# Sparse attention over 32 stored keys, feed-forward block and two layer normalizations

A Trainium2 kernel in raw Bass, and a series of changes to it. Each change is traced through the code, then its result is given.

The kernel handles 128 tiles of 128 rows as a software pipeline: every engine walks the same numbered slots, and the `LAG_` constants say how many slots after loading a tile reaches each stage. TensorE transposes a tile and forms its scores from float32r high and low parts. The sparse probabilities come from threshold steps, with a check and an exact `sort_tile` on VectorE for tiles that are still open. TensorE then transposes the probabilities per group of four tiles, and the output product, a first normalization, a hinge-based feed-forward stage and a second normalization follow, with the last tiles finished by separate ending functions. All order between engines comes from counting semaphores, mostly one increment per tile or per group, and eight PSUM banks are shared by hand between the stages.

## The inputs

The reference program's inputs, by name, type and shape:

~~~text
L0_attn_query: float32 [16, 1024, 512]
L0_attn_key_param: float32 [1, 32, 512]
L0_attn_Wq: float32 [512, 512]
L0_attn_bq: float32 [512]
L0_attn_Wk: float32 [512, 512]
L0_attn_bk: float32 [512]
L0_attn_Wv: float32 [512, 512]
L0_attn_bv: float32 [512]
L0_attn_Wo: float32 [512, 512]
L0_attn_bo: float32 [512]
L0_ffn_Win: float32 [512, 64]
L0_ffn_bin_: float32 [64]
L0_ffn_W1: float32 [64, 16]
L0_ffn_b1: float32 [64, 16]
L0_ffn_W2: float32 [64, 16]
L0_ffn_b2: float32 [64]
L0_ffn_Wout: float32 [64, 512]
L0_ffn_bout: float32 [512]
~~~

## The kernel

This version passes the check below. Parts that the changes do not touch are left out, as marked.

~~~python
from contextlib import ExitStack
import concourse.bass as bass
from concourse import mybir
F32 = mybir.dt.float32
F32R = mybir.dt.float32r
BF16 = mybir.dt.bfloat16
I32 = mybir.dt.int32
ALU = mybir.AluOpType
ACT = mybir.ActivationFunctionType
AX = mybir.AxisListType
P = 128
GROUP = 4
UNROLL = 16
LOWEST = -3.0e38
EPS = 1e-5
LAG_X = 0
LAG_SCORE = 1
LAG_SIDE = 2
LAG_STEP = 3
LAG_COUNT = 4
LAG_CHECK = 8
LAG_PROB = 9
LAG_G = 22
LAG_XB = 22
LAG_WO = 23
LAG_NORM1 = 24
LAG_Y = 25
LAG_YT = 26
LAG_S = 27
LAG_HINGE = 30
LAG_SPLIT = 34
LAG_OUT = 34
LAG_NORM2 = 35
LAG_FINAL = 36
FILL = 3
def build_kernel(nc, query, key_param, Wq, bq, Wk, bk, Wv, bv, Wo, bo,
                 Win, bin_, W1, b1, W2, b2, Wout, bout, out):
    B, L, D = query.shape
    S = key_param.shape[1]
    M, INNER = W1.shape
    HD = Wq.shape[1]
    E = 32
    H = HD // E
    C = D // P
    TILES = B * L // P
    KH = M * INNER // P
    HPC = P // S
    SCALE = 1.0 / float(E) ** 0.5
    TOP = 8
    assert D == HD == H * S == 512 and E == S == 32 and M * 2 == P and TILES % UNROLL == 0
    HALF = L // H
# ... lines 52 to 55 left out
    with ExitStack() as ctx:
        def sb(name, shape, dt=F32):
            return ctx.enter_context(nc.sbuf_tensor(name, shape, dt))
        def sem(name):
            return ctx.enter_context(nc.semaphore(name))
        XR, YR, OR, UR, HR = 4, 16, 4, 8, 2
        GR, STAGES = 2, 2
# ... lines 63 to 113 left out
        G_dram = nc.dram_tensor("G_of_heads", [H, P, C * D], F32, kind="Internal").ap()
# ... lines 115 to 137 left out
        END = 12
# ... lines 139 to 152 left out
        bq_c = sb("bq_c", [P, C])
        kpT = o_sb[:, 0, 0:C * S].rearrange("p (c n) -> p c n", c=C)
        keysT4 = o_sb[:, 1, :].rearrange("p (c n) -> p c n", c=C)
        banks = [ctx.enter_context(nc.psum_tensor(f"bank{i}", [P, 512], F32)) for i in range(8)]
        xT_ps, z_ps, uT_ps, o_ps, ys_ps, f_ps = (
            banks[0], [banks[1], banks[2]], banks[3], [banks[4], banks[5]], banks[6], banks[7])
        G_ps = banks[4:8]
        s_x = [sem(f"s_x{i}") for i in range(XR)]
        s_store = [sem(f"s_store{i}") for i in range(OR)]
        s_xT, s_xhi, s_xlo = sem("s_xT"), sem("s_xhi"), sem("s_xlo")
        s_score, s_top, s_cum, s_cand, s_tau = sem("s_score"), sem("s_top"), sem("s_cum"), sem("s_cand"), sem("s_tau")
        s_u1, s_above, s_side, s_sums, s_sumc, s_twice, s_inv, s_step = (
            sem("s_u1"), sem("s_above"), sem("s_side"), sem("s_sums"), sem("s_sumc"), sem("s_twice"),
            sem("s_inv"), sem("s_step"))
        s_count2 = sem("s_count2")
        s_differs, s_opens, s_checked = (
            sem("s_differs"), sem("s_opens"), sem("s_checked"))
        s_u, s_uT, s_p, s_o = sem("s_u"), sem("s_uT"), sem("s_p"), sem("s_o")
        s_V, s_Vc = sem("s_V"), sem("s_Vc")
        s_vT, s_vTc, s_Gmm, s_Gev = sem("s_vT"), sem("s_vTc"), sem("s_Gmm"), sem("s_Gev")
        s_Gst = [sem(f"s_Gst{r}") for r in range(STAGES)]
        s_G = [sem(f"s_G{r}") for r in range(GR)]
        s_xr = [sem(f"s_xr{i}") for i in range(YR)]
        s_r1, s_mean1, s_var1, s_ve1, s_rstd1, s_shift1 = (
            sem("s_r1"), sem("s_mean1"), sem("s_var1"), sem("s_ve1"), sem("s_rstd1"), sem("s_shift1"))
        s_y, s_yT, s_yTc, s_s = sem("s_y"), sem("s_yT"), sem("s_yTc"), sem("s_s")
        s_sc = sem("s_sc")
        s_hinge, s_acc = sem("s_hinge"), sem("s_acc")
        s_high, s_ones = sem("s_high"), sem("s_ones")
        s_upper, s_both, s_hi, s_lo = sem("s_upper"), sem("s_both"), sem("s_hi"), sem("s_lo")
        s_f, s_r2, s_mean2, s_var2 = sem("s_f"), sem("s_r2"), sem("s_mean2"), sem("s_var2")
        s_foldc, s_folds = sem("s_foldc"), sem("s_folds")
# ... lines 185 to 194 left out
        SLOTS = TILES + LAG_WO
        def slots(eng, slot, count=SLOTS):
            for n in range(count):
                slot(n // UNROLL, n % UNROLL)
        def in_range(turn, j, lag):
            return not isinstance(turn, int) or 0 <= turn * UNROLL + j - lag < TILES
        def pool_steps(turn, j):
            return isinstance(turn, int) and turn * UNROLL + j < LAG_WO
        def vector_finishes(turn, j):
            return turn * UNROLL + j >= TILES + FILL
        LAST = TILES - GROUP
        ENDING = (LAST - GROUP, LAST)
        FIRST_END = SLOTS - LAG_NORM2
        ON_VECTOR = LAST - 6 * GROUP
        ALONE_S = TILES - LAG_YT
        ALONE_F = TILES + UNROLL - LAG_OUT
        def s_place(i):
            return xT_ps if i >= ALONE_S else ys_ps
        def f_place(i):
            if i >= LAST - 2 * GROUP:
                return (f_ps, uT_ps, o_ps[0], o_ps[1])[i % GROUP]
            return uT_ps if i >= ALONE_F and i % 2 else f_ps
        FINAL_P = list(range(FIRST_END - 1, FIRST_END + 6))
        FINAL_V = [FIRST_END + 6, FIRST_END + 8, FIRST_END + 10]
        FINAL_A = [FIRST_END + 7, FIRST_END + 9, FIRST_END + 11]
        SQUARE_V = list(range(FIRST_END, FIRST_END + 6))
        SQUARE_A = list(range(FIRST_END + 6, TILES))
        def end_col(i):
            return slice(i - FIRST_END, i - FIRST_END + 1)
        def pair_cols(n):
            return slice(2 * n, 2 * n + 2)
# ... lines 226 to 238 left out
        SUMS = ENDING[0] // GROUP * KH
        def end_sums(g):
            return z_ps[g][0:M, :]
        def hinges(turn, j, half):
            n = turn * UNROLL + j - LAG_HINGE
            lead, q = n - n % GROUP, n % GROUP
            return [(lead, 2 * q + half)] if 0 <= lead < ENDING[0] else []
        def split_lead(turn, j):
            n = turn * UNROLL + j - LAG_SPLIT
            return n if 0 <= n < ENDING[0] and n % GROUP == 0 else None
        def split_of(lead):
            return end_split[ENDING.index(lead)] if lead in ENDING else (split[:], second[:])
        def so_far(turn, j, lag):
            n = turn * UNROLL + j - lag + 1
            return min(max(n, 0), TILES) if isinstance(n, int) else n
        def pair_place(turn, i):
            return (turn + i // UNROLL) % 2 * (H * C * P)
        def turns_of(turn, j, lag, ring):
            return turn * (UNROLL // ring) + (j - lag) // ring
        def batches(turn, j, half):
            lead = j - LAG_PROB
            if lead % GROUP < 2 and in_range(turn, j, LAG_PROB):
                yield lead - lead % GROUP, 2 * (lead % GROUP) + half
        def u_of(i):
            return u_sb[:, i // GROUP % 2, :, i % GROUP, :]
        def spread(row):
            return row.unsqueeze(2).broadcast_to([P, H, S])
        def by_head(row):
            return row.rearrange("p (h s) -> p h s", h=H)
        PIECES = H * C
        FIRST_UNIT = 5
        def pieces(turn, j):
            unit = turn * UNROLL + j - FIRST_UNIT
            return range(HPC * unit, HPC * unit + HPC) if 0 <= unit < PIECES // HPC else range(0)
        def piece(k):
            return k // (HPC * C), k // HPC % C, k % HPC
        def group_of(turn, i):
            return turn * (UNROLL // GROUP) + i // GROUP
        KEY_LOADS, Q_LOADS, WLOADS = 3, 2, 18
        FILLS = 14 + S
        CONSTS = FILLS + 4
        @block.sync
        def _(sp):
            loads = [
                (kp_sb, key_param[0]),
                (Wk_sb, Wk.rearrange("(c p) n -> p c n", p=P)),
                (bk_c[:], bk.rearrange("(c p) -> p c", p=P)),
                (Wq_sb, Wq.rearrange("(c p) n -> p c n", p=P)),
                (bq_c[:], bq.rearrange("(c p) -> p c", p=P)),
                (Wv_sb, Wv.rearrange("(c p) n -> p c n", p=P)),
                (bv_row, bv.rearrange("(a d) -> a d", a=1)),
                (Wo_sb, Wo.rearrange("(c p) n -> p c n", p=P)),
                (bo_row[:], bo.rearrange("(a d) -> a d", a=1)),
                (bout_row, bout.rearrange("(a d) -> a d", a=1)),
                (b2c[0:M, :], b2.rearrange("(m a) -> m a", a=1)),
# ... lines 294 to 312 left out
            LAG_STORE = LAG_FINAL + 2
            def slot(turn, j):
                base = turn * UNROLL
                if in_range(turn, j, 0) and base + j >= XR:
                    tile = x_tiles[turn, j]
                    sp.wait_ge(s_xT, base + j - XR + 1)
                    sp.dma_start(x_sb[:, j % XR, :], tile).then_inc(s_x[j % XR], 16)
                for k in pieces(turn, j - 2):
# ... lines 321 to 371 left out
        def _(pool):
# ... lines 373 to 399 left out
            def mean(t0, par, s_rows, total, s_mean, minus_mean, shift_sq, s_shift):
                if not isinstance(t0, int) or t0 >= 3:
                    pool.wait_ge(s_shift, t0 - 2)
                pool.wait_ge(s_rows, t0)
                nc.gpsimd.tensor_tensor(shift_sq[:, par:par + 1], total[:, par:par + 1], per_row_sq[:],
                                        ALU.mult).then_inc(s_mean, 1)
                nc.gpsimd.tensor_tensor(minus_mean[:, par:par + 1], total[:, par:par + 1], per_row[:],
                                        ALU.mult).then_inc(s_mean, 1)
# ... lines 408 to 421 left out
            def fold(s_in, t1, row, s_out):
                halves = by_head(row[:]).rearrange("p h (a s) -> p h a s", a=2)
                pool.wait_ge(s_in, t1)
                nc.gpsimd.tensor_tensor(halves[:, :, 0, :], halves[:, :, 0, :], halves[:, :, 1, :],
                                        ALU.add).then_inc(s_out, 1)
            def slot(turn, j):
                base = turn * UNROLL
                if in_range(turn, j, LAG_Y):
                    i = j - LAG_Y
                    norm(base + i + 1, i % 2, s_var1, var1, s_ve1, ve1, s_mean1, minus_mean1, s_rstd1, rstd1,
                         s_shift1, shift1, s_y)
                if in_range(turn, j, LAG_FINAL):
                    i = j - LAG_FINAL
                    norm(base + i + 1, i % 2, s_var2, var2, s_ve2, ve2, s_mean2, minus_mean2, s_rstd2, rstd2,
                         s_shift2, shift2, s_final)
                if base + j == TILES + LAG_SCORE:
                    pool.wait_ge(s_score, TILES)
                    for _, high in end_split:
                        nc.gpsimd.memset(high.bitcast(F32), 1.0).then_inc(s_ones, 1)
                if base + j == TILES + UNROLL:
                    nc.gpsimd.tensor_tensor(both_halves[:], ident[:, 0:M], ident[:, M:P], ALU.add).then_inc(s_halves, 1)
                    pool.wait_ge(s_halves, 1)
                    pool.wait_ge(s_p, TILES)
                    nc.gpsimd.tensor_tensor(w2_rows, both_halves[:].unsqueeze(1).broadcast_to([P, KH, M]),
                                            w2c[:].unsqueeze(2).broadcast_to([P, KH, M]), ALU.mult).then_inc(s_w2rows, 1)
                lead = split_lead(turn, j)
                if lead is not None and lead < ON_VECTOR:
                    pool.wait_ge(s_upper, lead // GROUP + 1)
                    nc.gpsimd.tensor_tensor(both[0:M, :], acc[0:M, :], both[0:M, :], ALU.add).then_inc(s_both, 1)
                    pool.wait_ge(s_hi, lead // GROUP + 1)
                    nc.gpsimd.tensor_tensor(split[M:P, :], both[0:M, :], split[0:M, :].bitcast(F32),
                                            ALU.subtract).then_inc(s_lo, 1)
                    pool.wait_ge(s_lo, lead // GROUP + 1)
                if in_range(turn, j, LAG_NORM1):
                    i = j - LAG_NORM1
                    mean(base + i + 1, i % 2, s_r1, sum1, s_mean1, minus_mean1, shift_sq1, s_shift1)
                if in_range(turn, j, LAG_NORM2):
                    i = j - LAG_NORM2
                    mean(base + i + 1, i % 2, s_r2, sum2, s_mean2, minus_mean2, shift_sq2, s_shift2)
# ... lines 461 to 472 left out
            def norm1(i):
                norm(i + 1, i % 2, s_var1, var1, s_ve1, ve1, s_mean1, minus_mean1, s_rstd1, rstd1, s_shift1, shift1, s_y)
            def mean_pair(n):
                cols = pair_cols(n)
                pool.wait_ge(s_r2, FIRST_END + 2 * n + 2)
                nc.gpsimd.tensor_tensor(shift_sq_end[:, cols], sum_end[:, cols], per_row_sq[:].broadcast_to([P, 2]),
                                        ALU.mult).then_inc(s_mean_end, 1)
                nc.gpsimd.tensor_tensor(minus_mean_end[:, cols], sum_end[:, cols], per_row[:].broadcast_to([P, 2]),
                                        ALU.mult).then_inc(s_mean_end, 1)
# ... lines 482 to 522 left out
        STEPS = ([("kpT", c) for c in range(C)] + [("keysT", c) for c in range(C)]
                 + [("WqT", c) for c in range(C)] + [("c", 0)] + [("A", c) for c in range(C)])
        def step_bank(n):
            return banks[4] if n == len(STEPS) - 1 else banks[n % 8]
        def done(name):
            return max(i for i, (n, _) in enumerate(STEPS) if n == name) + 1
        @block.tensor
        def _(pe):
            pe.wait_ge(s_wkeys, 16 * KEY_LOADS)
            pe.wait_ge(s_const, CONSTS)
            for n, (name, c) in enumerate(STEPS):
# ... lines 534 to 555 left out
                else:
                    if c == 0:
                        pe.wait_ge(s_sev, done("WqT"))
                    for k in range(C):
                        mm = nc.tensor.matmul(ps[:, k * P:(k + 1) * P], WqT[:, k, here], K_blk[:, k, :],
                                              start=True, stop=True)
                mm.then_inc(s_smm, 1)
            def three_pass(ps, hi, lo, w_hi, w_lo, start):
                for c in range(C):
                    nc.tensor.matmul(ps[:], hi[:, c, :], w_hi[:, c, :], start=start and c == 0, stop=False)
                    nc.tensor.matmul(ps[:], hi[:, c, :], w_lo[:, c, :], start=False, stop=False)
                    mm = nc.tensor.matmul(ps[:], lo[:, c, :], w_hi[:, c, :], start=False, stop=(c == C - 1))
                return mm
            def units_t(turn, j):
                base = turn * UNROLL
                i = j - LAG_YT
                pe.wait_ge(s_y, base + i + 1)
                if base + i >= 1:
                    pe.wait_ge(s_yTc, base + i)
                    if s_place(base + i - 1) is ys_ps:
                        pe.wait_ge(s_sc, base + i)
                for c in range(C):
                    mm = nc.tensor.transpose(ys_ps[:, c * P:(c + 1) * P], y_sb[:, i % YR, c * P:(c + 1) * P],
                                             ident[:])
                mm.then_inc(s_yT, 1)
            def units(turn, j):
# ... lines 582 to 585 left out
                if base + i == ALONE_S:
                    pe.wait_ge(s_xhi, TILES)
                    pe.wait_ge(s_xlo, TILES)
                elif base + i > ALONE_S:
# ... lines 590 to 594 left out
            def feed_forward(turn, j):
                base = turn * UNROLL
                i = j - LAG_OUT
                if i % GROUP == 0:
                    pe.wait_ge(s_lo, group_of(turn, i) + 1)
                    pe.wait_ge(s_high, group_of(turn, i) + 1)
                    if isinstance(turn, int) and base + i == 0:
                        pe.wait_ge(s_ready, C + 2)
                        pe.wait_ge(s_c, 5)
                if LAST - 2 * GROUP + 2 <= base + i < ENDING[0]:
# ... lines 605 to 609 left out
                if base + i == ALONE_F + 1:
                    pe.wait_ge(s_p, TILES)
                here = slice(i % GROUP * P, (i % GROUP + 1) * P)
                f, (parts, high) = f_place(base + i), split_of(base + i - i % GROUP)
                nc.tensor.matmul(f[:], parts[:, here], Wout_hi[:], start=True, stop=False)
                nc.tensor.matmul(f[:], high[:, here], Wout_lo[:], start=False, stop=True).then_inc(s_f, 1)
            def probabilities(turn, j, half):
                for lead, b in batches(turn, j, half):
                    base = turn * UNROLL
                    if b == 0:
                        pe.wait_ge(s_checked, group_of(turn, lead) + 1)
                    if not isinstance(turn, int) or base + lead + b >= 1:
                        pe.wait_ge(s_p, base + lead + b)
                    for a in range(HPC):
                        mm = nc.tensor.transpose(
                            uT_ps[:, a * P:(a + 1) * P],
                            u_sb[:, lead // GROUP % 2, HPC * b + a].rearrange("p g s -> p (g s)"), ident[:])
                    mm.then_inc(s_uT, 1)
            def slot(turn, j):
                base = turn * UNROLL
                if in_range(turn, j, LAG_SCORE):
                    i = j - LAG_SCORE
                    if base + i == 0:
                        pe.wait_ge(s_ready, C)
                        pe.wait_ge(s_c, 2)
                    pe.wait_ge(s_xhi, base + i + 1)
                    pe.wait_ge(s_xlo, base + i + 1)
                    if not isinstance(turn, int) or base + i >= 2:
                        pe.wait_ge(s_u1, base + i - 1)
                    z = z_ps[i % 2]
                    nc.tensor.matmul(z[:], pick_c[:], bias_rows[:], start=True, stop=False)
                    three_pass(z, xT_hi, xT_lo, A_hi, A_lo, start=False).then_inc(s_score, 1)
                lead = j - LAG_CHECK
                if lead % GROUP == 0 and in_range(turn, j, LAG_CHECK):
                    pe.wait_ge(s_differs, group_of(turn, lead) + 1)
                    if not isinstance(turn, int) or base + lead > 0:
                        pe.wait_ge(s_p, base + lead)
                    nc.tensor.matmul(uT_ps[0:1, 0:GROUP], ones_col[:], differs[:], start=True,
                                     stop=True).then_inc(s_opens, 1)
                if in_range(turn, j, LAG_X):
                    i = j - LAG_X
                    pe.wait_ge(s_x[i % XR], 16 * (turns_of(turn, j, LAG_X, XR) + 1))
                    if not isinstance(turn, int) or base + i >= 1:
                        pe.wait_ge(s_xhi, base + i)
                        pe.wait_ge(s_xlo, base + i)
                    for c in range(C):
                        mm = nc.tensor.transpose(xT_ps[:, c * P:(c + 1) * P], x_sb[:, i % XR, c * P:(c + 1) * P],
                                                 ident[:])
                    mm.then_inc(s_xT, 1)
                if in_range(turn, j, LAG_YT):
                    units_t(turn, j)
                probabilities(turn, j, 0)
                if in_range(turn, j, LAG_WO):
                    i = j - LAG_WO
                    if i % UNROLL == 0:
                        pe.wait_ge(s_p, base + i + UNROLL)
                    if isinstance(turn, int) and base + i == 0:
                        pe.wait_ge(s_Gev, PIECES)
# ... lines 668 to 707 left out
            def unit_sum(g, k):
                pe.wait_ge(s_hinge, SUMS + g * KH + k + 1)
                nc.tensor.matmul(end_sums(g), w2_rows[:, k, :], hinge[:, k % HR, :], start=(k == 1),
                                 stop=(k == KH - 1)).then_inc(s_kmm, 1)
            def add_acc(g):
                pe.wait_ge(s_acc, SUMS + (g + 1) * KH // 2)
                nc.tensor.matmul(end_sums(g), both_halves[:], acc[:], start=False, stop=False)
            def at(i, lag):
                return 0, i + lag
# ... lines 717 to 746 left out
        def _(act):
            for n, (name, c) in enumerate(STEPS):
                ps = step_bank(n)
                act.wait_ge(s_smm, n + 1)
                if name == "kpT":
                    nc.scalar.copy(kpT[:, c, :], ps[:, 0:S]).then_inc(s_sev, 1)
                elif name == "keysT":
                    nc.scalar.activation(keysT4[:, c, :].rearrange("p (a s) -> p a s", a=HPC),
                                         ps[:, 0:S].unsqueeze(1).broadcast_to([P, HPC, S]), ACT.Identity,
                                         bias=bk_c[:, c:c + 1]).then_inc(s_sev, 1)
                elif name == "WqT":
                    nc.scalar.copy(WqT[:, c, :], ps[:]).then_inc(s_sev, 1)
                elif name == "c":
                    nc.scalar.mul(c_full, ps[0:1, :], SCALE).then_inc(s_sev, 1)
                else:
                    nc.scalar.mul(A_hi[:, c, :], ps[:], SCALE).then_inc(s_sev, 1)
            def probabilities(turn, j, half):
                for lead, b in batches(turn, j, half):
                    base = turn * UNROLL
                    jc, h0 = (lead // GROUP) % C, HPC * b
                    act.wait_ge(s_uT, base + lead + b + 1)
                    if not isinstance(turn, int) or base + lead >= 2 * UNROLL:
                        act.wait_ge(s_o, base + (lead - lead % UNROLL) - 2 * UNROLL + h0 + HPC)
                    place = pT[:, bass.ds(pair_place(turn, lead) + h0 * C * P, HPC * C * P)]
                    nc.scalar.activation(place.rearrange("p (a c n) -> p a c n", a=HPC, c=C)[:, :, jc, :],
                                         uT_ps[:].rearrange("p (a n) -> p a n", a=HPC),
                                         ACT.Relu).then_inc(s_p, 1)
            def square(turn, j, lag, s_mean, s_before, n_before, shift_sq, s_ve, var, s_var):
                i = j - lag
                t0 = turn * UNROLL + i + 1
                act.wait_ge(s_mean, 2 * t0)
                if not isinstance(t0, int) or t0 >= 3:
                    act.wait_ge(s_ve, t0 - 2)
                if not isinstance(n_before, int) or n_before > 0:
                    act.wait_ge(s_before, n_before)
                nc.scalar.activation(unread[:], y_sb[:, i % YR, :], ACT.Square,
                                     bias=shift_sq[:, i % 2:i % 2 + 1], scale=1.0 / D ** 0.5,
                                     accum_out=var[:, i % 2:i % 2 + 1]).then_inc(s_var, 1)
            def copy_s(i):
                act.wait_ge(s_s, i + 1)
                if i >= 2 * GROUP:
                    act.wait_ge(s_hinge, (i // GROUP - 1) * KH)
                nc.scalar.activation(s_sb[:, i // GROUP % 2, i % GROUP * P:(i % GROUP + 1) * P], s_place(i)[:, 0:P],
                                     ACT.Identity, bias=bin_sb[:]).then_inc(s_sc, 1)
            def copy_yT(i):
                act.wait_ge(s_yT, i + 1)
                if i >= 1:
                    act.wait_ge(s_s, i)
                nc.scalar.copy(yT[:].rearrange("p c n -> p (c n)"), ys_ps[:]).then_inc(s_yTc, 1)
            def make_hinge(turn, j, half):
                for lead, k in hinges(turn, j, half):
                    g = lead // GROUP
                    if k == 0:
                        act.wait_ge(s_sc, lead + GROUP)
                    if lead > 0 or k >= HR:
                        act.wait_ge(s_acc, g * KH + k - HR + 1)
                    nc.scalar.activation(hinge[:, k % HR, :], s_sb[:, g % 2, :], ACT.Relu,
                                         bias=b1c[:, k:k + 1], scale=w1c[:, k:k + 1]).then_inc(s_hinge, 1)
            def slot(turn, j):
# ... lines 806 to 809 left out
                if lead is not None:
                    act.wait_ge(s_acc, (lead // GROUP + 1) * KH)
                    if lead > 0:
                        act.wait_ge(s_lo, lead // GROUP)
                        act.wait_ge(s_high, lead // GROUP)
                    nc.scalar.copy(both[0:M, :], acc[M:P, :]).then_inc(s_upper, 1)
                if in_range(turn, j, LAG_COUNT):
                    i = j - LAG_COUNT
                    act.wait_ge(s_u, base + i + 1)
                    if (not isinstance(turn, int) or base + i >= UR) and i % GROUP == 0:
                        act.wait_ge(s_differs, group_of(turn, i) - 1)
                    if not isinstance(turn, int) or base + i >= 1:
                        act.wait_ge(s_count2, base + i)
# ... lines 823 to 843 left out
                if lead is not None:
                    act.wait_ge(s_both, lead // GROUP + 1)
                    if lead > 0:
                        act.wait_ge(s_f, lead)
                    nc.scalar.copy(split_of(lead)[0][0:M, :], both[0:M, :]).then_inc(s_hi, 1)
                    nc.scalar.copy(split_of(lead)[1][0:M, :], both[0:M, :]).then_inc(s_high, 1)
                if in_range(turn, j, LAG_X):
                    i = j - LAG_X
                    act.wait_ge(s_xT, base + i + 1)
                    if not isinstance(turn, int) or base + i >= 1:
                        act.wait_ge(s_score, base + i)
                    nc.scalar.copy(xT_hi[:].rearrange("p c n -> p (c n)"), xT_ps[:]).then_inc(s_xhi, 1)
                if in_range(turn, j, LAG_YT):
                    copy_yT(base + j - LAG_YT)
                probabilities(turn, j, 0)
                if in_range(turn, j, LAG_SIDE):
# ... lines 860 to 864 left out
                    if (not isinstance(turn, int) or base + i >= UR) and i % GROUP == 0:
                        act.wait_ge(s_differs, group_of(turn, i) - 1)
                    nc.scalar.activation(side[:], u_raw[:, i % 2, :], ACT.Sign,
                                         accum_out=count1[:, i % UR:i % UR + 1]).then_inc(s_side, 1)
# ... lines 869 to 883 left out
                if turn == 0 and j == 4:
                    act.wait_ge(s_vT, 2)
                    nc.scalar.copy(VT_rep, G_ps[0][:]).then_inc(s_vTc, 1)
                for k in pieces(turn, j):
                    act.wait_ge(s_Gmm, k + 1)
                    if k % HPC == 0 and k >= HPC * STAGES:
                        act.wait_ge(s_Gst[k // HPC % STAGES], 16 * HPC * (k // HPC // STAGES))
                    nc.scalar.copy(y_sb[:, k % (HPC * STAGES), :], G_ps[k % HPC][:]).then_inc(s_Gev, 1)
            slots(act, slot)
            def end_hinge(g, k):
                n = g * KH + k
                if k == 0:
                    act.wait_ge(s_sc, ENDING[g] + GROUP)
                if k % HR == 0:
                    act.wait_ge(s_acc, SUMS + n // HR if n >= HR else SUMS - 1)
                elif n >= HR:
                    act.wait_ge(s_kmm, n // HR)
                else:
                    act.wait_ge(s_acc, SUMS)
                nc.scalar.activation(hinge[:, k % HR, :], s_sb[:, ENDING[g] // GROUP % 2, :], ACT.Relu,
                                     bias=b1c[:, k:k + 1], scale=w1c[:, k:k + 1]).then_inc(s_hinge, 1)
            def round_sum(g):
                parts, high = end_split[g]
                act.wait_ge(s_kmm, (g + 1) * KH // 2)
                act.wait_ge(s_ones, 2)
                nc.scalar.copy(parts[0:M, :], end_sums(g)).then_inc(s_hi, 1)
                act.wait_ge(s_hi, ENDING[g] // GROUP + 1)
                nc.scalar.copy(high[0:M, :], parts[0:M, :].bitcast(F32)).then_inc(s_high, 1)
            def square_end(i):
                n = i - SQUARE_A[0]
                act.wait_ge(s_mean_end, 2 * ((i - FIRST_END) // 2 + 1))
                if n > 0:
                    act.wait_ge(s_sq_a, n)
                else:
                    act.wait_ge(s_var1, TILES)
                nc.scalar.activation(unread[:], y_sb[:, i % YR, :], ACT.Square, bias=shift_sq_end[:, end_col(i)],
                                     scale=1.0 / D ** 0.5, accum_out=var_end[:, end_col(i)]).then_inc(s_sq_a, 1)
            copy_s(LAST)
            end_hinge(0, 0)
            copy_yT(TILES - 3)
            end_hinge(0, 1)
            end_hinge(0, 2)
            square(0, TILES - 1 + LAG_NORM1, LAG_NORM1, s_mean1, s_var2, FIRST_END, shift_sq1, s_ve1, var1, s_var1)
# ... lines 927 to 947 left out
        def _(dve):
            dve.wait_ge(s_const, CONSTS)
            for c in range(C):
                dve.wait_ge(s_sev, done("kpT") + c + 1)
                for a in range(HPC):
                    rows = slice(a * S, (a + 1) * S)
                    cp = nc.vector.tensor_copy(K_blk[rows, c, rows], keysT4[rows, c, 0:S])
                cp.then_inc(s_blk, 1)
            dve.wait_ge(s_sev, done("c"))
            nc.vector.tensor_copy(bias_rows[0:1, :], c_full).then_inc(s_c, 1)
            dve.wait_ge(s_c, 1)
            nc.vector.tensor_tensor(bias_rows[E:E + 1, :], c_full, bias_rows[0:1, :].bitcast(F32),
                                    ALU.subtract).then_inc(s_c, 1)
            for c in range(C):
                dve.wait_ge(s_sev, done("c") + c + 1)
                nc.vector.scalar_tensor_tensor(A_lo[:, c, :], step_bank(done("c") + c)[:], SCALE,
                                               A_hi[:, c, :].bitcast(F32), ALU.mult, ALU.subtract).then_inc(s_ready, 1)
            def sort_tile(par, q):
                scores = u_sb[:, par, :, bass.ds(q, 1), :].rearrange("p h g s -> p h (g s)")
                nc.vector.tensor_copy(rest, scores)
                dve.drain()
                for h in range(H):
                    nc.vector.max(top8[:, h, :], rest[:, h, :])
                dve.drain()
                nc.vector.tensor_copy(ranked[:, :, 0, :], top8[:])
                with dve.Fori(1, S // TOP) as r:
                    for h in range(H):
                        nc.vector.match_replace(rest[:, h, :], top8[:, h, :], rest[:, h, :], LOWEST)
                    dve.drain()
                    for h in range(H):
                        nc.vector.max(top8[:, h, :], rest[:, h, :])
                    dve.drain()
                    nc.vector.tensor_copy(ranked[:, :, bass.ds(r, 1), :].rearrange("p h a k -> p h (a k)"), top8[:])
                dve.drain()
                for h in range(H):
                    nc.vector.tensor_tensor_scan(rest[:, h, :], ones_s[:], ranked[:, h].rearrange("p r k -> p (r k)"),
                                                 0.0, ALU.mult, ALU.add)
                dve.drain()
                nc.vector.scalar_tensor_tensor(rest, rest, -1.0, rank_inv[:].unsqueeze(1).broadcast_to(
                    [P, H, S]), ALU.add, ALU.mult)
                dve.drain()
                nc.vector.tensor_reduce(tau[:], rest, AX.X, ALU.max)
                dve.drain()
                nc.vector.scalar_tensor_tensor(scores, tau[:].unsqueeze(2).broadcast_to([P, H, S]), -1.0,
                                               scores, ALU.mult, ALU.add)
                dve.drain()
            def residual(t1, ps, s_prod, other, s_other, n_other, rows, total, s_mean, s_rows):
                dve.wait_ge(s_prod, t1)
                dve.wait_ge(s_other, n_other)
                if not isinstance(t1, int) or t1 >= 3:
                    dve.wait_ge(s_mean, 2 * t1 - 4)
                nc.vector.scalar_tensor_tensor(rows, ps[:], 0.0, other, ALU.add, ALU.add,
                                               accum_out=total).then_inc(s_rows, 1)
            def make_y(i):
                dve.wait_ge(s_y, i)
                dve.wait_ge(s_shift1, i + 1)
                nc.vector.tensor_scalar(y_sb[:, i % YR, :], y_sb[:, i % YR, :], rstd1[:, i % 2:i % 2 + 1],
                                        shift1[:, i % 2:i % 2 + 1], ALU.mult, ALU.add).then_inc(s_y, 1)
            def lower_half(row):
                return by_head(row[:])[:, :, 0:S // 2]
            def slot(turn, j):
# ... lines 1009 to 1011 left out
                if checks:
                    g = group_of(turn, lead)
                    dve.wait_ge(s_count2, base + lead + GROUP)
                    if not isinstance(turn, int) or base + lead > 0:
                        dve.wait_ge(s_opens, g)
                    places = slice(lead % UR, lead % UR + GROUP)
                    nc.vector.tensor_tensor(differs[:], count1[:, places], count2[:, places],
                                            ALU.not_equal).then_inc(s_differs, 1)
                if in_range(turn, j, LAG_STEP):
                    t1 = base + (j - LAG_STEP) + 1
# ... lines 1022 to 1025 left out
                    dve.wait_ge(s_sumc, t1)
                    nc.vector.tensor_scalar(twice[:], sum_side[:], float(S), 2.0, ALU.add, ALU.max).then_inc(s_twice, 1)
                if in_range(turn, j, LAG_NORM1):
                    i = j - LAG_NORM1
# ... lines 1030 to 1051 left out
                if late is not None and late >= ON_VECTOR:
                    dve.wait_ge(s_hi, late // GROUP + 1)
                    nc.vector.tensor_tensor(split[M:P, :], both[0:M, :], split[0:M, :].bitcast(F32),
                                            ALU.subtract).then_inc(s_lo, 1)
# ... lines 1056 to 1073 left out
                if in_range(turn, j, LAG_X):
                    i = j - LAG_X
                    dve.wait_ge(s_xhi, base + i + 1)
                    nc.vector.tensor_tensor(
                        xT_lo[:].rearrange("p c n -> p (c n)"), xT_ps[:],
                        xT_hi[:].bitcast(F32).rearrange("p c n -> p (c n)"), ALU.subtract
                    ).then_inc(s_xlo, 1)
                if turn == 0 and j == 1:
                    dve.wait_ge(s_wload, 16 * WLOADS)
                    nc.vector.tensor_copy(Wout_hi[:], Wout_sb).then_inc(s_ready, 1)
                    nc.vector.tensor_copy(rounded, bout_row).then_inc(s_c, 1)
                    dve.wait_ge(s_ready, C + 1)
                    nc.vector.tensor_tensor(Wout_lo[0:M, :], Wout_sb[0:M, :], Wout_hi[0:M, :].bitcast(F32),
                                            ALU.subtract).then_inc(s_ready, 1)
                    dve.wait_ge(s_c, 3)
                    nc.vector.tensor_copy(Wout_lo[M:M + 1, :], rounded.bitcast(F32)).then_inc(s_c, 1)
                    nc.vector.tensor_tensor(Wout_lo[M + E:M + E + 1, :], bout_row, rounded.bitcast(F32),
                                            ALU.subtract).then_inc(s_c, 1)
                if checks:
                    g = group_of(turn, lead)
                    dve.wait_ge(s_opens, g + 1)
                    dve.wait_ge(s_u, so_far(turn, j, LAG_STEP))
                    nc.vector.tensor_reduce(open_any[:], uT_ps[0:1, 0:GROUP], AX.X, ALU.max)
                    dve.drain()
                    with dve.If(dve.value_load(open_any[:], min_val=0, max_val=P) > 0):
                        nc.vector.tensor_copy(open_tiles[:], uT_ps[0:1, 0:GROUP])
                        dve.drain()
                        with dve.Fori(0, GROUP) as q:
                            nc.vector.tensor_copy(open_now[:], open_tiles[:, bass.ds(q, 1)])
                            dve.drain()
                            with dve.If(dve.value_load(open_now[:], min_val=0, max_val=P) > 0):
                                sort_tile(lead // GROUP % 2, q)
                    dve.nop().then_inc(s_checked, 1)
                if in_range(turn, j, LAG_SCORE):
                    i = j - LAG_SCORE
# ... lines 1109 to 1127 left out
                if in_range(turn, j, LAG_SCORE):
                    i = j - LAG_SCORE
                    dve.wait_ge(s_cand, base + i + 1)
                    nc.vector.tensor_reduce(tau[:], cum[:], AX.X, ALU.max).then_inc(s_tau, 1)
                    dve.wait_ge(s_tau, base + i + 1)
                    if not isinstance(base, int) or base + i >= 2:
# ... lines 1134 to 1150 left out
            def residual_end(i):
                dve.wait_ge(s_f, i + 1)
                dve.wait_ge(s_yT, i + 1)
                nc.vector.scalar_tensor_tensor(y_sb[:, i % YR, :], f_place(i)[:], 0.0, y_sb[:, i % YR, :], ALU.add,
                                               ALU.add, accum_out=sum_end[:, end_col(i)]).then_inc(s_r2, 1)
            def square_end(i):
                n = i - FIRST_END
                dve.wait_ge(s_mean_end, 2 * (n // 2 + 1))
                if n > 0:
                    dve.wait_ge(s_sq_v, n)
                nc.vector.scalar_tensor_tensor(side[:], y_sb[:, i % YR, :], minus_mean_end[:, end_col(i)],
                                               y_sb[:, i % YR, :], ALU.add, ALU.mult,
                                               accum_out=var_end[:, end_col(i)]).then_inc(s_sq_v, 1)
# ... lines 1164 to 1176 left out
            def rest_of_sum(g):
                parts = end_split[g][0]
                dve.wait_ge(s_hi, ENDING[g] // GROUP + 1)
                nc.vector.tensor_tensor(parts[M:P, :], end_sums(g), parts[0:M, :].bitcast(F32),
                                        ALU.subtract).then_inc(s_lo, 1)
# ... lines 1182 to 1214 left out
_INS = ['query', 'key_param', 'Wq', 'bq', 'Wk', 'bk', 'Wv', 'bv', 'Wo', 'bo']
_FFN = ['Win', 'bin_', 'W1', 'b1', 'W2', 'b2', 'Wout', 'bout']
_NAMES = ['L0_attn_' + n for n in _INS] + ['L0_ffn_' + n for n in _FFN]
_OUTS = [((16, 1024, 512), 'float32')]
def kernel(**inputs):
# ... lines 1220 to 1225 left out
    for name in _NAMES:
        a = _np.ascontiguousarray(inputs[name])
        arrays[f"in_{name}_dram"] = a
        args.append(nc.dram_tensor(f"in_{name}_dram", a.shape, _mybir.dt.from_np(a.dtype), kind="ExternalInput").ap())
    for i, (shape, dtype) in enumerate(_OUTS):
        dt = _mybir.dt.from_np(_np.dtype(dtype))
        args.append(nc.dram_tensor(f"out_{i}_dram", shape, dt, kind="ExternalOutput").ap())
# ... lines 1233 to 1237 left out
~~~

## The check

Each version is built for the chip and then run in the instruction-level simulator with its race detector on. The run must end, and the outputs must be finite and agree with the reference within bounds. A version can fail by a data race (a PSUM bank conflict among them), a semaphore race, a deadlock, NaN or inf, wrong values, a read of memory that it has not written, or a refusal by the build. The simulator fills memory that was never written with NaN and refuses most reads of bytes that still belong to an earlier tile.

## Change 1, to the kernel above

~~~diff
--- before.py
+++ after.py
@@ -907,8 +907,7 @@
                 act.wait_ge(s_kmm, (g + 1) * KH // 2)
                 act.wait_ge(s_ones, 2)
                 nc.scalar.copy(parts[0:M, :], end_sums(g)).then_inc(s_hi, 1)
-                act.wait_ge(s_hi, ENDING[g] // GROUP + 1)
-                nc.scalar.copy(high[0:M, :], parts[0:M, :].bitcast(F32)).then_inc(s_high, 1)
+                nc.scalar.copy(high[0:M, :], end_sums(g)).then_inc(s_high, 1)
             def square_end(i):
                 n = i - SQUARE_A[0]
                 act.wait_ge(s_mean_end, 2 * ((i - FIRST_END) // 2 + 1))
~~~

The change makes round_sum copy high[0:M, :] from end_sums(g) instead of from parts[0:M, :], and removes the s_hi wait between its two copies. Two things are to be checked: whether ScalarE's second read of end_sums(g) is kept apart from the read of that bank in rest_of_sum, which waits on s_hi, and whether high[0:M, :] still receives the same rounded values as parts[0:M, :].

`end_sums(g)` is `z_ps[g][0:M, :]`, so for `g` = 0 it is partitions 0 to 63 of `banks[1]`. ScalarE's first copy reads that bank and raises `s_hi` on completion. The 30 groups before `ENDING[0]` = 120 leave `s_hi` at 30, so this copy makes it 31. `rest_of_sum(0)` waits for `ENDING[g] // GROUP + 1` = 31 and then reads the same 64 partitions on VectorE. The second copy now reads them too, but it stands behind that increment and reports only on `s_high`, which `rest_of_sum` does not wait for. Nothing orders the two reads. The Trainium skill's PSUM page counts two engines in one bank and quadrant as a collision, reads against reads included, and says colliding readers mostly get wrong data.

The rounded values hold by themselves. The wait for `s_kmm` at 4 covers the group's four `unit_sum` matmuls, and `slot` likewise fills both members of its pair from one source, `both[0:M, :]`. The data race on the bank decides.

Verdict: it fails with a data race.

Result: the version failed with a data race.

~~~text
PsumBankConflict: PSUM bank conflict (core 0): DVE READ(bank1) and the earlier Activation READ(bank1) both use PSUM bank 1, partitions 0-31, and nothing orders them: the earlier instruction is Activation instruction #1766 and engine DVE is only synchronized with Activation instructions through #1765. Two engines may not access one 2048-byte PSUM bank within the same 32-partition quadrant at the same time, reads included and whether or not their bytes overlap (here partitions 0-63 on Activation and 0-63 on DVE): the bank is one single-ported RAM per partition and the hardware does not arbitrate. On trn2 the NEFF runs to completion and NRT reports TRAINIUM_NC_ERROR_TYPE_PSUM_COLLISION (NRT_EXEC_COMPLETED_WITH_ERR, code 1004), a colliding read can return corrupted data and a colliding Activation or DVE write is mostly dropped; measured for every pairing of a PE write, an Activation read or write and a DVE read or write in one block, clean across quadrants and across banks. Order the two with a semaphore wait, or put them on different banks. (neuron-cc's scheduler fences such pairs, in a pass concourse does not run; Tile serializes the accesses to each PSUM bank.)
[cut]
~~~

## Change 2, to the kernel above

~~~diff
--- before.py
+++ after.py
@@ -759,6 +759,10 @@
                 elif name == "c":
                     nc.scalar.mul(c_full, ps[0:1, :], SCALE).then_inc(s_sev, 1)
                 else:
+                    if c == 0:
+                        act.wait_ge(s_xT, 1)
+                        nc.scalar.copy(xT_hi[:].rearrange("p c n -> p (c n)"), xT_ps[:]).then_inc(s_xhi, 1)
+                        act.wait_ge(s_smm, n + 1)
                     nc.scalar.mul(A_hi[:, c, :], ps[:], SCALE).then_inc(s_sev, 1)
             def probabilities(turn, j, half):
                 for lead, b in batches(turn, j, half):
@@ -784,6 +788,9 @@
                                      accum_out=var[:, i % 2:i % 2 + 1]).then_inc(s_var, 1)
             def copy_s(i):
                 act.wait_ge(s_s, i + 1)
+                if i == 0:
+                    act.wait_ge(s_ready, C + 2)
+                    act.wait_ge(s_c, 5)
                 if i >= 2 * GROUP:
                     act.wait_ge(s_hinge, (i // GROUP - 1) * KH)
                 nc.scalar.activation(s_sb[:, i // GROUP % 2, i % GROUP * P:(i % GROUP + 1) * P], s_place(i)[:, 0:P],
~~~

The change adds a ScalarE copy of xT_ps into xT_hi, with an s_xhi increment, before the first A_hi evacuation, and adds s_ready and s_c waits to copy_s. Two things are to be checked: whether s_xhi still counts one copy per tile alongside the LAG_X copy in slot, and whether TensorE can raise s_xT to 1 without needing anything ScalarE does after that wait.

The added copy sits at step 13, the first "A" step, behind thirteen evacuations, and raises `s_xhi` to 1. `slot` at turn 0, `j` = 0 still runs the `LAG_X` copy of tile 0. That copy waits for `s_xT` at 1, already reached, skips `s_score` because `base + i >= 1` is false, and writes all of `xT_hi` again. Apart from that `s_xT` wait, the printed lines between the two writes make ScalarE wait only on `s_smm`, up to 17, which TensorE raises before its slots. No semaphore wait orders the second write after the first, so `xT_hi` has a write-write race.

Tile 0 also counts twice, a second fault: tile 1's wait for `s_xhi` at 2 passes on tile 0's copies. The double write is met first, because tile 1's wait cannot pass before that second write has raised `s_xhi` to 2.

TensorE's first "A" step waits for `s_sev` at `done("WqT")` = 12 and its last one at `done("c")` = 13, both met by the thirteen evacuations. Tile 0's transposes wait for `s_x[0]` and skip `s_xhi` and `s_xlo`. The added `s_xT` wait is therefore met.

Verdict: it fails with a data race.

Result: the version failed with a data race.

~~~text
RaceCondition: Single-core race (core 0)
WRITE(xT_hi) without proper synchronization with prior op WRITE(xT_hi) which is Activation instruction #14, but this WRITE is only synchronized with Activation instructions through #13.
Prior Instruction I-12472 : ACT TensorCopy wait:S[s_xT]>=1 out=[dt.float32r@xT_hi_set:[[512, 128], [1, 512]]] in=[dt.float32@bank0_set:[[512, 128], [1, 512]]]  update:S[s_xhi]++1
Current Instruction I-12482 : ACT TensorCopy wait:S[s_xT]>=1 out=[dt.float32r@xT_hi_set:[[512, 128], [1, 512]]] in=[dt.float32@bank0_set:[[512, 128], [1, 512]]]  update:S[s_xhi]++1
~~~

## Change 3, to the kernel above

~~~diff
--- before.py
+++ after.py
@@ -441,8 +441,7 @@
                 if base + j == TILES + UNROLL:
                     nc.gpsimd.tensor_tensor(both_halves[:], ident[:, 0:M], ident[:, M:P], ALU.add).then_inc(s_halves, 1)
                     pool.wait_ge(s_halves, 1)
-                    pool.wait_ge(s_p, TILES)
-                    nc.gpsimd.tensor_tensor(w2_rows, both_halves[:].unsqueeze(1).broadcast_to([P, KH, M]),
+                    nc.gpsimd.tensor_tensor(w2_rows[:], both_halves[:].unsqueeze(1).broadcast_to([P, KH, M]),
                                             w2c[:].unsqueeze(2).broadcast_to([P, KH, M]), ALU.mult).then_inc(s_w2rows, 1)
                 lead = split_lead(turn, j)
                 if lead is not None and lead < ON_VECTOR:
~~~

The change removes GpSimd's s_p wait before the product that fills w2_rows and writes the destination as w2_rows[:]. Two things are to be checked: whether waits that GpSimd has already passed, such as those in norm, order every earlier access to the memory behind w2_rows before this write, and whether w2_rows[:] names the same elements in the same shape as w2_rows.

The block stands at `base + j == TILES + UNROLL`, slot 144, and the removed line asked for `s_p` at 128. In slot 143 GpSimd ran `mean` for tile 119, which waits for `s_r1` at 120. The VectorE helper `residual` raises the row count that `mean` takes, and it passes `dve.wait_ge(s_prod, t1)` before it reads the tile's product from `ps`. TensorE handles that product under `LAG_WO`: tile 119 in slot 142, tile 112 in slot 135. At tile 112, `i % UNROLL == 0` holds and `pe.wait_ge(s_p, base + i + UNROLL)` asks for 112 + 16 = 128. GpSimd is therefore already past a wait that cannot be met while `s_p` is below 128, and every access the removed line ordered still precedes the write.

`unit_sum` indexes `w2_rows[:, k, :]`, so the name has three dimensions, and both inputs are broadcast to `[P, KH, M]`. `[:]` takes the whole first dimension and leaves the other two as they are. Elements and shape stay the same, and `s_w2rows` still rises once.

Verdict: it passes the check.

Result: the version passed the check.
